# Tail of the last batch: feed-forward work split into halves and rows in attention order, on all five engines

A Trainium2 kernel in raw Bass, reviewed for correctness before it was run.

## The reference

~~~python
import numpy as np
import jax
import jax.numpy as jnp
def _softmax(x, axis=-1):
    return jax.nn.softmax(x, axis=axis)
def _gelu(x):
    return jax.nn.gelu(x, approximate=True)
def _silu(x):
    return jax.nn.silu(x)
def _sigmoid(x):
    return jax.nn.sigmoid(x)
def _layernorm(x, axis=-1, eps=1e-05):
    m = jnp.mean(x, axis=axis, keepdims=True)
    v = jnp.var(x, axis=axis, keepdims=True)
    return (x - m) / jnp.sqrt(v + eps)
def _scatter_add(tgt, idx, src, axis=0):
    return tgt.at[idx].add(src)
def _segment_sum(src, seg, n):
    return jax.ops.segment_sum(src, seg, n)
kernel_name = 'mk_lm_tower_d1_tok_ids2048_r4_d5cfec'
def setup_inputs(seed: int=0):
    np.random.seed(seed)
    _w = jnp.asarray
    def _rec_inputs():
        import jax
        import jax.numpy as jnp
        _rk = jax.random.key(seed)
        x = jax.random.randint(jax.random.fold_in(_rk, 1), (8, 512), 0, 12564, jnp.int32)
        return x
    x = _rec_inputs()
    def _L0_tok_setup():
        import jax, jax.numpy as jnp
        import numpy as np
        VOCAB = 50257
        EMBED_DIM = 512
        N_LAYERS = 2
        LOCAL_D = EMBED_DIM // 2 // N_LAYERS
        EMBD_D = EMBED_DIM - LOCAL_D * (2 * N_LAYERS - 1)
        KERNEL = 3
        B, T = (16, 512)
        def positional_encoding(max_len, d_model):
            depth = d_model // 2
            positions = jnp.arange(max_len, dtype=jnp.float32)[:, None]
            depths = jnp.arange(depth, dtype=jnp.float32)[None, :] / depth
            angle_rads = positions * (1.0 / 10000.0 ** depths)
            return jnp.concatenate([jnp.sin(angle_rads), jnp.cos(angle_rads)], axis=-1)
        def softpos_axis1(x, spos):
            n_subpos = spos.shape[0]
            m = x[:, :n_subpos, :]
            sel = jax.nn.softmax(m, axis=1)
            ext = jnp.einsum('bjt,jk->bkt', sel, spos)
            return jnp.concatenate([x, ext], axis=1)
        key = jax.random.key(seed)
        ks = jax.random.split(key, 6)
        return {'sequences': jax.random.randint(ks[0], (B, T), 0, VOCAB), 'emb_table': jax.random.normal(ks[1], (VOCAB, EMBD_D), dtype=jnp.float32), 'conv_w': jax.random.normal(ks[2], (LOCAL_D, EMBD_D, KERNEL), dtype=jnp.float32) * 0.05, 'conv_b': jax.random.normal(ks[3], (LOCAL_D,), dtype=jnp.float32) * 0.05, 'spos0': jax.random.normal(ks[4], (LOCAL_D, LOCAL_D), dtype=jnp.float32) * 0.05, 'spos1': jax.random.normal(ks[5], (LOCAL_D, LOCAL_D), dtype=jnp.float32) * 0.05}
    _L0_tok_all = _L0_tok_setup()
    _L0_tok_in = {k: v for k, v in _L0_tok_all.items() if k in ('emb_table', 'conv_w', 'conv_b', 'spos0', 'spos1')}
    del _L0_tok_all
    def _L0_attn_setup():
        import jax, jax.numpy as jnp
        import numpy as np
        HIDDEN = 512
        KEY = 512
        EPS = 1e-05
        key = jax.random.key(seed)
        k1, k2, k3 = jax.random.split(key, 3)
        B, S = (4, 512)
        x = jax.random.normal(k1, (B, S, HIDDEN), dtype=jnp.float32)
        bq = 1.0 / np.sqrt(HIDDEN)
        qkv = jax.random.uniform(k2, (HIDDEN, KEY * 3), minval=-bq, maxval=bq, dtype=jnp.float32)
        bo = 1.0 / np.sqrt(KEY)
        o_proj = jax.random.uniform(k3, (KEY, HIDDEN), minval=-bo, maxval=bo, dtype=jnp.float32)
        gamma = jnp.ones((HIDDEN,), dtype=jnp.float32)
        beta = jnp.zeros((HIDDEN,), dtype=jnp.float32)
        return {'x': x, 'qkv': qkv, 'o_proj': o_proj, 'gamma': gamma, 'beta': beta}
    _L0_attn_all = _L0_attn_setup()
    _L0_attn_in = {k: v for k, v in _L0_attn_all.items() if k in ('qkv', 'o_proj', 'gamma', 'beta')}
    del _L0_attn_all
    def _L0_ffn_setup():
        import jax, jax.numpy as jnp
        import numpy as np
        QMAX = 127.0
        QMIN = -128.0
        key = jax.random.key(seed)
        k1, k2, k3 = jax.random.split(key, 3)
        B, N, D, O = (4, 1024, 512, 512)
        x = jax.random.normal(k1, (B, N, D), dtype=jnp.float32)
        weight = jax.random.normal(k2, (O, D), dtype=jnp.float32)
        bias = jax.random.normal(k3, (O,), dtype=jnp.float32)
        return {'x': x, 'weight': weight, 'bias': bias}
    _L0_ffn_all = _L0_ffn_setup()
    _L0_ffn_in = {k: v for k, v in _L0_ffn_all.items() if k in ('weight', 'bias')}
    del _L0_ffn_all
    return {'x': x, 'L0_tok_emb_table': _L0_tok_in['emb_table'], 'L0_tok_conv_w': _L0_tok_in['conv_w'], 'L0_tok_conv_b': _L0_tok_in['conv_b'], 'L0_tok_spos0': _L0_tok_in['spos0'], 'L0_tok_spos1': _L0_tok_in['spos1'], 'L0_attn_qkv': _L0_attn_in['qkv'], 'L0_attn_o_proj': _L0_attn_in['o_proj'], 'L0_attn_gamma': _L0_attn_in['gamma'], 'L0_attn_beta': _L0_attn_in['beta'], 'L0_ffn_weight': _L0_ffn_in['weight'], 'L0_ffn_bias': _L0_ffn_in['bias']}
def reference(x, L0_tok_emb_table, L0_tok_conv_w, L0_tok_conv_b, L0_tok_spos0, L0_tok_spos1, L0_attn_qkv, L0_attn_o_proj, L0_attn_gamma, L0_attn_beta, L0_ffn_weight, L0_ffn_bias):
    import jax
    import jax.numpy as jnp
    def _L0_tok_ref(sequences, emb_table, conv_w, conv_b, spos0, spos1):
        import jax, jax.numpy as jnp
        import numpy as np
        VOCAB = 50257
        EMBED_DIM = 512
        N_LAYERS = 2
        LOCAL_D = EMBED_DIM // 2 // N_LAYERS
        EMBD_D = EMBED_DIM - LOCAL_D * (2 * N_LAYERS - 1)
        KERNEL = 3
        B, T = (16, 512)
        def positional_encoding(max_len, d_model):
            depth = d_model // 2
            positions = jnp.arange(max_len, dtype=jnp.float32)[:, None]
            depths = jnp.arange(depth, dtype=jnp.float32)[None, :] / depth
            angle_rads = positions * (1.0 / 10000.0 ** depths)
            return jnp.concatenate([jnp.sin(angle_rads), jnp.cos(angle_rads)], axis=-1)
        def softpos_axis1(x, spos):
            n_subpos = spos.shape[0]
            m = x[:, :n_subpos, :]
            sel = jax.nn.softmax(m, axis=1)
            ext = jnp.einsum('bjt,jk->bkt', sel, spos)
            return jnp.concatenate([x, ext], axis=1)
        seq_len = sequences.shape[1]
        x = emb_table[sequences] * jnp.sqrt(jnp.float32(EMBD_D))
        x = x + positional_encoding(seq_len, EMBD_D)[None]
        x = jnp.transpose(x, (0, 2, 1))
        dilation = 1
        x_pad = jnp.pad(x, ((0, 0), (0, 0), ((KERNEL - 1) * dilation, 0)))
        xc = jax.lax.conv_general_dilated(x_pad, conv_w, window_strides=(1,), padding='VALID', rhs_dilation=(dilation,), dimension_numbers=('NCH', 'OIH', 'NCH'))
        xc = xc + conv_b[None, :, None]
        y0 = softpos_axis1(x, spos0)
        y1 = softpos_axis1(xc, spos1)
        return jnp.concatenate([y0, y1], axis=1)
    def _L0_attn_ref(x, qkv, o_proj, gamma, beta):
        import jax, jax.numpy as jnp
        import numpy as np
        HIDDEN = 512
        KEY = 512
        EPS = 1e-05
        residual = x
        mu = jnp.mean(x, axis=-1, keepdims=True)
        var = jnp.mean((x - mu) ** 2, axis=-1, keepdims=True)
        x_norm = (x - mu) / jnp.sqrt(var + EPS) * gamma + beta
        q = x_norm @ qkv[:, :KEY]
        k = x_norm @ qkv[:, KEY:2 * KEY]
        v = x_norm @ qkv[:, 2 * KEY:]
        scale = 1.0 / jnp.sqrt(jnp.float32(KEY))
        scores = jnp.einsum('bsk,btk->bst', q, k) * scale
        S_len = x.shape[1]
        causal = jnp.tril(jnp.ones((S_len, S_len), dtype=bool))
        scores = jnp.where(causal[None], scores, -jnp.inf)
        attn = jax.nn.softmax(scores, axis=-1)
        out = attn @ v
        out = out @ o_proj
        return out + residual
    def _L0_ffn_ref(x, weight, bias):
        import jax, jax.numpy as jnp
        import numpy as np
        QMAX = 127.0
        QMIN = -128.0
        w_max = jnp.clip(jnp.max(jnp.abs(weight), axis=1, keepdims=True), 1e-08, None)
        w_scale = w_max / QMAX
        w_q = jnp.clip(jnp.round(weight / w_scale), QMIN, QMAX).astype(jnp.int8)
        w_scale = w_scale.squeeze(1).astype(jnp.float32)
        x_max = jnp.max(jnp.abs(x), axis=2, keepdims=True)
        x_scale = jnp.maximum(x_max / QMAX, 1e-12)
        x_q = jnp.clip(jnp.round(x / x_scale), QMIN, QMAX).astype(jnp.int8)
        acc = jnp.einsum('bnd,od->bno', x_q.astype(jnp.int32), w_q.astype(jnp.int32))
        y = acc.astype(jnp.float32) * x_scale.astype(jnp.float32) * w_scale[None, None, :]
        y = y + bias
        return y.astype(x.dtype)
    h = _L0_tok_ref(x, L0_tok_emb_table, L0_tok_conv_w, L0_tok_conv_b, L0_tok_spos0, L0_tok_spos1)
    h = h + _L0_attn_ref(_layernorm(h, axis=-1), L0_attn_qkv, L0_attn_o_proj, L0_attn_gamma, L0_attn_beta)
    h = h + _L0_ffn_ref(_layernorm(h, axis=-1), L0_ffn_weight, L0_ffn_bias)
    return h
_drawn_inputs = setup_inputs
def setup_inputs(seed=0):
    import zlib
    import numpy as np
    out = dict(_drawn_inputs(seed))
    spreads = {'L0_attn_gamma': (1.0, 0.6), 'L0_attn_beta': (0.0, 0.369)}
    factors = {'L0_tok_conv_b': 7.64}
    for name, (base, spread) in spreads.items():
        noise = np.random.default_rng([zlib.crc32(name.encode()), seed]).standard_normal(out[name].shape)
        drawn = base * np.exp(spread * noise) if base else spread * noise
        out[name] = jnp.asarray(drawn.astype(out[name].dtype))
    for name, factor in factors.items():
        out[name] = (out[name] * factor).astype(out[name].dtype)
    return out
~~~

## The kernel before

This version passed the check below.

Parts that the change does not touch are left out, as marked.

~~~python
from contextlib import ExitStack
import numpy as np
import concourse.bass as bass
from concourse import mybir
F32 = mybir.dt.float32
F32R = mybir.dt.float32r
BF16 = mybir.dt.bfloat16
I32 = mybir.dt.int32
U32 = mybir.dt.uint32
ALU = mybir.AluOpType
ACT = mybir.ActivationFunctionType
AX_X = mybir.AxisListType.X
P = 128
B = 8
T = 512
E = 128
NT = 4
TAPS = 3
PAD = TAPS - 1
EPS = 1e-5
QMAX = 127.0
ROUND = 12582912.0
MASKED = -3.0e38
EMB_SCALE = float(np.sqrt(np.float32(E)))
QK_SCALE = float(np.float32(1.0) / np.sqrt(np.float32(T)))
ROW_ORDER = (3, 2, 1, 0)
PT_AT = (0, 1, 3, 6)
S_BANK = (1, 0, 1, 0)
LN_STEPS = 10
def is_first(b):
    return isinstance(b, int) and b == 0
def flat(x):
    return x[:, :, :].rearrange("p a b -> p (a b)")
def program(nc, x_idx, emb, pos, conv_w, conv_b, spos0, spos1, wq_t, wk_t, wv_t, wo, gamma, beta,
            ffn_w, ffn_b, out):
    with ExitStack() as ctx:
        def sb(name, shape, dt=F32):
            return ctx.enter_context(nc.sbuf_tensor(name, shape, dt))
        def sem(name):
            return ctx.enter_context(nc.semaphore(name))
        idx_all = sb("idx_all", [P, B * NT], I32)
        idx_cur = sb("idx_cur", [P, NT], I32)
        pos_sb = sb("pos_sb", [P, NT, E])
        ident = sb("ident", [P, P])
        ident_bf = sb("ident_bf", [P, P], BF16)
# ... lines 46 to 113 left out
        acc = [ctx.enter_context(nc.psum_tensor(f"acc{i}", [P, T], F32)) for i in range(4)]
        tok = [ctx.enter_context(nc.psum_tensor(f"tok{i}", [P, T], F32)) for i in range(2)]
        tr = [ctx.enter_context(nc.psum_tensor(f"tr{i}", [P, T], F32)) for i in range(2)]
# ... lines 117 to 183 left out
        def steps(eng, step):
# ... lines 185 to 187 left out
            step(B - 1, ffn=True, token=False)
        def lone_wait(eng, semaphore, value):
            eng.wait_ge(semaphore, value)
            eng.sem_inc(passed[eng], 1)
        @block.sync
        def _(sp):
            sp.dma_start(idx_all[:, :], x_idx).then_inc(loads["idx"], 16)
            sp.dma_start(raw_q[:, :, :], wq_t.rearrange("(c p) n -> p c n", p=P)).then_inc(loads["wq"], 16)
            sp.dma_start(pos_sb[:, :, :], pos.rearrange("(j p) e -> p j e", p=P)).then_inc(loads["pos"], 16)
            sp.dma_start(conv_f[:, :, :], conv_w).then_inc(loads["small_w"], 16)
            sp.dma_start(conv_bias[:, :], conv_b.rearrange("(p a) -> p a", a=1)).then_inc(loads["small_w"], 16)
            sp.dma_start(spos_f[:, 0, :], spos0).then_inc(loads["small_w"], 16)
            sp.dma_start(spos_f[:, 1, :], spos1).then_inc(loads["small_w"], 16)
            sp.dma_start(gam[:, :], gamma).then_inc(loads["small_w"], 16)
            sp.dma_start(bet[:, :], beta).then_inc(loads["small_w"], 16)
            sp.wait_ge(gathered, 64)
            for name, dst, src in (("wk", raw_k, wk_t), ("wv", raw_v, wv_t),
                                   ("wo", raw_o, wo), ("ffn_w", raw_f, ffn_w)):
                sp.dma_start(dst[:, :, :], src.rearrange("(c p) n -> p c n", p=P)).then_inc(loads[name], 16)
            sp.dma_start(fb_bc[:, :], ffn_b.rearrange("(a n) -> a n", a=1).to_broadcast([P, T]))\
              .then_inc(loads["ffn_b"], 16)
            def store(b):
                for i in range(NT):
                    sp.wait_ge(out_ready, b * NT + (i + 1))
                    sp.dma_start(out[b, i * P:(i + 1) * P, :], f[:, i, :]).then_inc(stored, 16)
            with sp.Fori(0, B) as b:
                store(b)
            sp.wait_ge(stored, B * NT * 16)
        @block.gpsimd
        def _(pool):
            pool.memset(ident[:, :], 0.0).then_inc(consts, 1)
            pool.memset(mask_f, 0.0).then_inc(consts, 1)
            pool.memset(ones[:, :], 1.0).then_inc(consts, 1)
            pool.memset(round_c[:, :], ROUND).then_inc(consts, 1)
            pool.memset(minus_half[:, :], -0.5).then_inc(consts, 1)
            pool.wait_ge(consts, 5)
            pool.affine_select(out=ident[:, :], in_=ident[:, :], compare_op=ALU.not_equal, fill=1.0,
                               base=0, pattern=[[-1, P]], channel_multiplier=1).then_inc(consts, 1)
            pool.affine_select(out=mask_f, in_=mask_f, compare_op=ALU.is_ge, fill=MASKED,
                               base=0, pattern=[[-1, P]], channel_multiplier=1).then_inc(consts, 1)
            pool.memset(x_hi[:, 0:PAD].bitcast(F32), 0.0).then_inc(pads, 1)
            pool.memset(x_lo[:, 0:PAD].bitcast(F32), 0.0).then_inc(pads, 1)
            pool.wait_ge(loads["idx"], 16)
            def gather(b):
                if not is_first(b):
                    pool.wait_ge(gathered, b * 64)
                    pool.wait_ge(xs_ready, b)
                pool.tensor_copy(idx_cur[:, :], idx_all[:, bass.ts(b, NT)]).then_inc(idx_copied, 1)
                for j in range(NT):
                    lone_wait(pool, idx_copied, b + 1)
                    pool.indirect_dma_start(
                        xg[:, j, :], None, emb,
                        bass.IndirectOffsetOnAxis(ap=idx_cur[:, j:j + 1].bitcast(U32), axis=0))\
                        .then_inc(gathered, 16)
            def ln_constants(t):
                n = t * LN_STEPS
                m, v = mv_h[:, :, 0], mv_h[:, :, 1]
                lone_wait(pool, h_stats, t * 8 + 8)
                pool.tensor_scalar(ve, v, 1.0, EPS, ALU.mult, ALU.add).then_inc(ln_step, 1)
                pool.wait_ge(ln_step, n + 1)
                pool.tensor_tensor(r1, ve, minus_half[:, :], ALU.pow).then_inc(ln_step, 1)
                pool.wait_ge(ln_step, n + 2)
                pool.tensor_tensor(r1sq, r1, r1, ALU.mult).then_inc(ln_step, 1)
                pool.wait_ge(ln_step, n + 3)
                pool.tensor_tensor(vr, v, r1sq, ALU.mult).then_inc(ln_step, 1)
                lone_wait(pool, ln_step, n + 4)
                pool.tensor_scalar(vre, vr, 1.0, EPS, ALU.mult, ALU.add).then_inc(ln_step, 1)
                pool.wait_ge(ln_step, n + 5)
                pool.tensor_tensor(r2, vre, minus_half[:, :], ALU.pow).then_inc(ln_step, 1)
                pool.wait_ge(ln_step, n + 6)
                pool.tensor_tensor(scale_z, r1, r2, ALU.mult).then_inc(ln_step, 1)
                if not is_first(t):
                    lone_wait(pool, u_ready, t * NT)
                pool.tensor_scalar(scale_u, r1, 1.0, 1.0, ALU.mult, ALU.add).then_inc(ln_step, 1)
                pool.tensor_tensor(mr, m, r1, ALU.mult).then_inc(ln_step, 1)
                lone_wait(pool, ln_step, n + 9)
                pool.tensor_scalar(bias_u, mr, -1.0, 0.0, ALU.mult, ALU.add).then_inc(ln_step, 1)
            def ffn_constants(b):
                lone_wait(pool, f_stats, b * 8 + 8)
                pool.tensor_scalar(fneg, mv_f[:, :, 0], -1.0, 0.0, ALU.mult, ALU.add).then_inc(f_step, 1)
                pool.tensor_scalar(fve, mv_f[:, :, 1], 1.0, EPS, ALU.mult, ALU.add).then_inc(f_step, 1)
                pool.wait_ge(f_step, b * 3 + 2)
                pool.tensor_tensor(fr, fve, minus_half[:, :], ALU.pow).then_inc(f_step, 1)
            def add_bias(b):
                for i in range(NT):
                    pool.wait_ge(h2_ready, b * NT + (i + 1))
                    pool.tensor_tensor(h2b[:, i, :], h2[:, i, :], fb_bc[:, :], ALU.add).then_inc(h2b_ready, 1)
            def add_out(b):
                for i in range(NT):
                    pool.wait_ge(f_ready, b * NT + (i + 1))
                    pool.wait_ge(h2b_ready, b * NT + (i + 1))
                    pool.tensor_tensor(f[:, i, :], f[:, i, :], h2b[:, i, :], ALU.add).then_inc(out_ready, 1)
            def zt_lo_part(t):
                for j in range(NT):
                    pool.wait_ge(zt_hi, t * NT + (j + 1))
                    pool.tensor_tensor(zt_lo_sb[:, j, :], zt[:, j, :], zt_hi_sb[:, j, :].bitcast(F32),
                                       ALU.subtract).then_inc(zt_lo, 1)
            def step(b, ffn, token, rows):
                if ffn:
                    ffn_constants(b - 1)
                if rows:
                    gather(b + 2)
                if ffn:
                    add_bias(b - 1)
                if token:
                    ln_constants(b + 1)
                if ffn:
                    add_out(b - 1)
                if token:
                    zt_lo_part(b + 1)
            gather(0)
            gather(1)
            ln_constants(0)
            pool.wait_ge(loads["ffn_b"], 16)
            step(0, ffn=False, token=True, rows=True)
            with pool.Fori(1, B - 2) as b:
                step(b, ffn=True, token=True, rows=True)
            step(B - 2, ffn=True, token=True, rows=False)
            step(B - 1, ffn=True, token=False, rows=False)
            ffn_constants(B - 1)
            add_bias(B - 1)
            add_out(B - 1)
        @block.scalar
        def _(act):
            def copy(dst, src):
                return act.activation(dst, src, ACT.Copy)
            def exp_rows(t, n, src):
                for j in range(NT):
                    ins = act.activation(ex[:, j, :], src[:, j, :], ACT.Exp, bias=nmx[:, j:j + 1],
                                         accum_out=esum[:, j:j + 1])
                ins.then_inc(tok_exp, 1)
            def tok_x_exp(t):
                act.wait_ge(tok_max, t * 2 + 1)
                if not is_first(t):
                    act.wait_ge(tok_ps, t * 7)
                exp_rows(t, 0, xs)
            def tok_x(t):
                act.wait_ge(tok_ps, t * 7 + 1)
# ... lines 326 to 328 left out
                copy(h[:, 0, :], tok[0][:, :])
                copy(x_hi[:, PAD:], tok[0][:, :]).then_inc(x_split_hi, 1)
            def tok_sel(t, n):
                act.wait_ge(tok_ps, t * 7 + (2, 6)[n])
                copy(sel_hi[:, :], tok[1][:, :]).then_inc(sel_split_hi, 1)
            def tok_conv(t):
                act.wait_ge(tok_ps, t * 7 + 3)
                act.activation(h[:, 2, :], tok[0][:, :], ACT.Identity, bias=conv_bias[:, 0:1]).then_inc(h_tile, 1)
            def tok_ext0(t):
                act.wait_ge(tok_ps, t * 7 + 4)
                copy(h[:, 1, :], tok[1][:, :]).then_inc(h_tile, 1)
            def tok_conv_exp(t):
                act.wait_ge(tok_max, t * 2 + 2)
                exp_rows(t, 1, tok[0][:, :].rearrange("p (j e) -> p j e", j=NT))
            def tok_ext1(t):
                act.wait_ge(tok_ps, t * 7 + 7)
                copy(h[:, 3, :], tok[0][:, :]).then_inc(h_tile, 1)
            def product_hi(b, stage, j):
                dst, ps, hi = (qt_hi_sb, q_ps, q_hi) if stage == "Q" else (v_hi_sb, v_ps, v_hi)
                act.wait_ge(ps, b * NT + (j + 1))
                copy(dst[:, j, :], acc[j][:, :]).then_inc(hi, 1)
            def zt_full_part(t, j):
                act.wait_ge(zt_ps, t * NT + (j + 1))
                act.activation(zt[:, j, :], tr[j % 2][:, :], ACT.Identity, bias=bet[:, j:j + 1],
                               scale=gam[:, j:j + 1]).then_inc(zt_full, 1)
            def qt_copy(b, j):
                act.wait_ge(qt_ps, b * NT + (j + 1))
                copy(q_t[:, j, :], tr[j % 2][:, :].bitcast(BF16)[:, 0:T]).then_inc(qt_ready, 1)
            def softmax_exp(b, n):
                i = ROW_ORDER[n]
                act.wait_ge(s_max, b * NT + (n + 1))
                act.activation(prob[:, i, 0:(i + 1) * P], tok[S_BANK[n]][:, 0:(i + 1) * P], ACT.Exp,
                               bias=nrow[:, i:i + 1], accum_out=rsum[:, i:i + 1]).then_inc(p_exp, 1)
            def pt_hi_part(b, n):
                i = ROW_ORDER[n]
# ... lines 364 to 366 left out
            def residual(t, after_h2):
                act.wait_ge(ln_step, t * LN_STEPS + LN_STEPS)
                if after_h2:
                    act.wait_ge(h2_ready, t * NT)
                for j in range(NT):
                    act.activation(u[:, j, :], h[:, j, :], ACT.Identity, bias=bias_u[:, j:j + 1],
# ... lines 373 to 384 left out
            def step(b, ffn, token):
# ... lines 386 to 433 left out
                if token:
                    residual(b + 1, True)
            def projection_hi(name, raw, dst):
                act.wait_ge(loads[name], 16)
                for j in range(NT):
                    copy(dst[:, j, :], raw[:, j, :]).then_inc(raw_hi, 1)
            def qk_copy(j):
                act.wait_ge(wprod_ps, j + 1)
                act.activation(h2b[:, j, :], acc[j][:, :], ACT.Copy, scale=QK_SCALE).then_inc(prod_copied, 1)
            def vo_hi_part(j):
                act.wait_ge(wprod_ps, NT + j + 1)
                copy(vo_hi[:, j, :], acc[j][:, :]).then_inc(prod_copied, 1)
            act.wait_ge(consts, 7)
            act.wait_ge(loads["small_w"], 16 * 6)
# ... lines 448 to 455 left out
            tok_conv_exp(0)
            qk_copy(1)
            tok_sel(0, 1)
            qk_copy(2)
            projection_hi("wv", raw_v, wv_hi)
            tok_ext1(0)
            qk_copy(3)
            act.wait_ge(wprod_ps, NT)
            projection_hi("wo", raw_o, v_hi_sb)
            vo_hi_part(0)
            vo_hi_part(1)
            for j in range(NT):
                zt_full_part(0, j)
            vo_hi_part(2)
            vo_hi_part(3)
            act.wait_ge(raw_lo, 16)
            residual(0, False)
            steps(act, step)
            centre(B - 1)
            round_rows(B - 1, range(NT))
            for j in range(NT):
                qt_copy(B - 1, j)
        @block.tensor
        def _(pe):
            def split_product(out_ap, parts, masked=False, late=None):
                lhs_lo = [(l[1], r[0]) for l, r in parts]
                rhs_lo = [(l[0], r[1]) for l, r in parts]
                lows = rhs_lo + lhs_lo if late and late[0] == "lhs" else lhs_lo + rhs_lo
                terms = [(l[0], r[0]) for l, r in parts] + lows
                for n, (l, r) in enumerate(terms):
                    if late and n == 2 * len(parts):
                        pe.wait_ge(late[1], late[2])
                    last = n == len(terms) - 1
                    ins = pe.matmul(out_ap, l, r, start=(n == 0), stop=(last and not masked))
                return ins
            def tok_x(t):
                pe.wait_ge(xs_ready, t + 1)
                for j in range(NT):
                    ins = pe.transpose(tok[0][:, j * P:(j + 1) * P], xs[:, j, :], ident[:, :])
                ins.then_inc(tok_ps, 1)
            def tok_sel(t, n):
                pe.wait_ge(tok_norm, t * 2 + n + 1)
                if n == 1:
                    pe.wait_ge(h_tile, t * 3 + 2)
                for j in range(NT):
                    ins = pe.transpose(tok[1][:, j * P:(j + 1) * P], ex[:, j, :], ident[:, :])
                ins.then_inc(tok_ps, 1)
            def tok_conv(t):
                pe.wait_ge(x_split_lo, t + 1)
# ... lines 505 to 513 left out
            def tok_conv_t(t):
                pe.wait_ge(h_tile, t * 3 + 1)
                for j in range(NT):
                    ins = pe.transpose(tok[0][:, j * P:(j + 1) * P], h[:, 2, j * P:(j + 1) * P], ident[:, :])
                ins.then_inc(tok_ps, 1)
            def q_tile(b, j):
                pe.wait_ge(zt_hi, b * NT + NT)
                if not is_first(b):
                    pe.wait_ge(h2_ready, (b - 1) * NT + (j + 1))
                split_product(acc[j][:, :],
                              [((qk_hi[:, c, j * P:(j + 1) * P], qk_lo[:, c, j * P:(j + 1) * P]),
# ... lines 525 to 543 left out
            def z_t(t, j):
# ... lines 545 to 547 left out
                for i in range(NT):
                    ins = pe.transpose(tr[j % 2][:, i * P:(i + 1) * P], z[:, i, j * P:(j + 1) * P], ident[:, :])
                ins.then_inc(zt_ps, 1)
            def p_t(b, n):
                i = ROW_ORDER[n]
# ... lines 553 to 556 left out
                for k in range(i + 1):
                    ins = pe.transpose(tok[S_BANK[n]][:, k * P:(k + 1) * P], prob[:, i, k * P:(k + 1) * P],
                                       ident[:, :])
                ins.then_inc(pt_ps, 1)
            def attend(b, n):
                i = ROW_ORDER[n]
                a = PT_AT[i]
                pe.wait_ge(pt_hi, b * NT + (n + 1))
                if n == 0:
                    pe.wait_ge(v_lo, b * NT + NT)
                if not is_first(b):
                    pe.wait_ge(f_ready, (b - 1) * NT + (n + 1))
                split_product(acc[n][:, :],
                              [((pt_hi_sb[:, a + k, :], pt_lo_sb[:, a + k, :]),
                                (v_hi_sb[:, k, :], v_lo_sb[:, k, :])) for k in range(i + 1)],
                              late=("lhs", pt_lo, b * NT + (n + 1))).then_inc(o_ps, 1)
            def q_transposes(b, tiles):
                for j in tiles:
                    pe.wait_ge(q_ready, b * NT + NT)
                    if j >= 2:
                        pe.wait_ge(qt_ready, b * NT + (j - 1))
                    dst = tr[j % 2][:, :].bitcast(BF16)
                    for i in range(NT):
                        ins = pe.transpose(dst[:, i * P:(i + 1) * P], q_bf[:, i, j * P:(j + 1) * P], ident_bf[:, :])
                    ins.then_inc(qt_ps, 1)
            def feed_forward(b, last=False):
                for i in range(NT):
                    pe.wait_ge(qt_ready, b * NT + NT)
                    if last:
                        pe.wait_ge(h2_ready, b * NT + (i + 1))
                    else:
                        pe.wait_ge(v_lo, (b + 1) * NT + (i + 1))
                    for j in range(NT):
                        ins = pe.matmul(acc[i][:, :], q_t[:, j, i * P:(i + 1) * P], w_t[:, j, :],
                                        start=(j == 0), stop=(j == NT - 1))
                    ins.then_inc(f_ps, 1)
            def weight_transposes():
                for j in range(NT):
                    pe.wait_ge(w_quant, NT)
                    if j >= 2:
                        pe.wait_ge(w_done, j - 1)
                    else:
                        pe.wait_ge(zt_full, NT)
                    dst = tr[j % 2][:, :].bitcast(BF16)
                    for i in range(NT):
                        ins = pe.transpose(dst[:, i * P:(i + 1) * P], q_bf[:, i, j * P:(j + 1) * P], ident_bf[:, :])
                    ins.then_inc(w_ps, 1)
                pe.wait_ge(w_done, 3)
                pe.wait_ge(w_stats, 4)
                pe.matmul(tr[0][:, :], ones[:, :], ws_diag,
                          start=True, stop=True).then_inc(w_ps, 1)
                pe.wait_ge(w_done, 5)
            def step(b, ffn, token):
# ... lines 610 to 651 left out
                for n in range(1, NT):
                    attend(b, n)
            def weights_product(half, j):
                pe.wait_ge(raw_lo, 8 * half + 8)
                if half:
                    pe.wait_ge(prod_split, j + 1)
                cols = slice(j * P, (j + 1) * P)
                parts = [((wv_hi[:, c, cols], wv_lo[:, c, cols]), (v_hi_sb[:, c, :], v_lo_sb[:, c, :])) if half else
                         ((v_hi_sb[:, c, cols], v_lo_sb[:, c, cols]), (qt_hi_sb[:, c, :], qt_lo_sb[:, c, :]))
                         for c in range(NT)]
                split_product(acc[j][:, :], parts).then_inc(wprod_ps, 1)
            pe.wait_ge(consts, 7)
            pe.wait_ge(pads, 2)
            pe.wait_ge(split_ready, 6)
            tok_x(0)
            tok_sel(0, 0)
            tok_conv(0)
            weights_product(0, 0)
            tok_ext(0, 0)
            tok_conv_t(0)
            weights_product(0, 1)
            tok_sel(0, 1)
            weights_product(0, 2)
            tok_ext(0, 1)
            weights_product(0, 3)
            weights_product(1, 0)
            weights_product(1, 1)
            for j in range(NT):
                z_t(0, j)
            weights_product(1, 2)
            weights_product(1, 3)
            pe.wait_ge(prod_split, 8)
            steps(pe, step)
            q_transposes(B - 1, range(NT))
            feed_forward(B - 1, last=True)
        @block.vector
        def _(dve):
            def sub(dst, full, hi):
                return dve.tensor_tensor(dst, full, hi.bitcast(F32), ALU.subtract)
            def spread(x):
                return x.unsqueeze(2).to_broadcast([P, NT, E])
            def tok_xs(t):
                dve.wait_ge(gathered, t * 64 + 64)
                if not is_first(t):
                    dve.wait_ge(tok_ps, (t - 1) * 7 + 1)
                dve.scalar_tensor_tensor(out=flat(xs), in0=flat(xg), scalar=EMB_SCALE, in1=flat(pos_sb),
                                         op0=ALU.mult, op1=ALU.add).then_inc(xs_ready, 1)
                dve.wait_ge(xs_ready, t + 1)
                dve.tensor_reduce(nmx[:, :], xs[:, :, :], AX_X, ALU.max, negate=True).then_inc(tok_max, 1)
            def tok_softmax(t, n):
                dve.wait_ge(tok_exp, t * 2 + n + 1)
                dve.reciprocal(ersum[:, :], esum[:, :]).then_inc(tok_rec, 1)
                dve.wait_ge(tok_rec, t * 2 + n + 1)
                dve.tensor_tensor(ex[:, :, :], ex[:, :, :], spread(ersum[:, :]), ALU.mult).then_inc(tok_norm, 1)
            def tok_x(t):
                dve.wait_ge(x_split_hi, t + 1)
# ... lines 708 to 711 left out
            def tok_conv_max(t):
                dve.wait_ge(tok_ps, t * 7 + 5)
                dve.tensor_reduce(nmx[:, :], tok[0][:, :].rearrange("p (j e) -> p j e", j=NT), AX_X, ALU.max,
                                  negate=True).then_inc(tok_max, 1)
            def h_statistics(t, tiles):
                for j in tiles:
# ... lines 718 to 722 left out
            def h_moments(t):
                lone_wait(dve, h_stats, t * 8 + NT)
                for j in range(NT):
                    dve.bn_aggr(mv_h[:, j, :], st_h[:, j, :]).then_inc(h_stats, 1)
            def normalise(t):
                dve.wait_ge(ln_step, t * LN_STEPS + 7)
                if is_first(t):
                    dve.wait_ge(split_ready, 6)
                for j in range(NT):
                    dve.tensor_scalar(z[:, j, :], h[:, j, :], mv_h[:, j, 0:1], scale_z[:, j:j + 1],
                                      ALU.subtract, ALU.mult).then_inc(z_ready, 1)
            def product_lo(b, stage, j):
                hi, lo, hi_ready, lo_ready = ((qt_hi_sb, qt_lo_sb, q_hi, q_lo) if stage == "Q" else
                                              (v_hi_sb, v_lo_sb, v_hi, v_lo))
                dve.wait_ge(hi_ready, b * NT + (j + 1))
                sub(lo[:, j, :], acc[j][:, :], hi[:, j, :]).then_inc(lo_ready, 1)
            def row_max(b, n):
                i = ROW_ORDER[n]
                dve.wait_ge(s_ps, b * NT + (n + 1))
                dve.tensor_reduce(nrow[:, i:i + 1], tok[S_BANK[n]][:, 0:(i + 1) * P], AX_X, ALU.max,
                                  negate=True).then_inc(s_max, 1)
            def row_reciprocal(b):
                dve.wait_ge(p_exp, b * NT + NT)
                dve.reciprocal(rrec[:, :], rsum[:, :]).then_inc(p_rec, 1)
            def zt_hi_part(t, j):
                dve.wait_ge(zt_full, t * NT + (j + 1))
# ... lines 749 to 766 left out
            def h2_statistics(b, n):
                dve.wait_ge(h2_ready, b * NT + (n + 1))
                i = ROW_ORDER[n]
                dve.bn_stats(st_f[:, i, :], h2[:, i, :]).then_inc(f_stats, 1)
            def h2_moments(b):
                lone_wait(dve, f_stats, b * 8 + NT)
                for i in range(NT):
                    dve.bn_aggr(mv_f[:, i, :], st_f[:, i, :]).then_inc(f_stats, 1)
            def quant_max(b):
                for i in range(NT):
                    dve.wait_ge(y_ready, b * NT + (i + 1))
                    dve.tensor_reduce(amax[:, i:i + 1], y[:, i, :], AX_X, ALU.max, apply_absolute_value=True)\
                       .then_inc(f_scale, 1)
            def quant_scale(b):
                dve.wait_ge(f_scale, b * 8 + 4)
                dve.wait_ge(f_step, b * 3 + 3)
                dve.tensor_tensor(fra, fr, amax, ALU.mult).then_inc(f_scale, 1)
                dve.wait_ge(f_scale, b * 8 + 5)
                if not is_first(b):
                    dve.wait_ge(f_ready, b * NT)
                dve.tensor_scalar(fxs, fra, 1.0 / QMAX, 1e-12, ALU.mult, ALU.max).then_inc(f_scale, 1)
                dve.wait_ge(f_scale, b * 8 + 6)
                dve.reciprocal(fxr, fxs).then_inc(f_scale, 1)
                dve.wait_ge(f_scale, b * 8 + 7)
                dve.tensor_tensor(finv, fr, fxr, ALU.mult).then_inc(f_scale, 1)
            def quantise(b, tiles):
                for i in tiles:
                    dve.wait_ge(rounded, b * NT + (i + 1))
                    dve.tensor_scalar(q_bf[:, i, :], y[:, i, :], ROUND, None, ALU.subtract).then_inc(q_ready, 1)
            def dequantise(b):
                for i in range(NT):
                    dve.wait_ge(f_ps, b * NT + (i + 1))
                    if not is_first(b):
                        dve.wait_ge(stored, b * 64)
                    dve.scalar_tensor_tensor(out=f[:, i, :], in0=acc[i][:, :],
                                             scalar=fxs[:, i:i + 1], in1=ws_bc[:, :], op0=ALU.mult,
                                             op1=ALU.mult).then_inc(f_ready, 1)
            def weight_scales():
                dve.wait_ge(loads["ffn_w"], 16)
                dve.tensor_reduce(wmax[:, :], raw_f[:, :, :], AX_X, ALU.max, apply_absolute_value=True)\
                   .then_inc(w_stats, 1)
                dve.wait_ge(w_stats, 1)
                dve.tensor_scalar(wscale[:, :], wmax[:, :], 1e-8, 1.0 / QMAX, ALU.max, ALU.mult).then_inc(w_stats, 1)
                dve.wait_ge(w_stats, 2)
                dve.reciprocal(wrecip[:, :], wscale[:, :]).then_inc(w_stats, 1)
                dve.wait_ge(raw_lo, 2 * NT)
                for j in range(NT):
                    ins = dve.tensor_scalar(ws_diag[:, j * P:(j + 1) * P], ident[:, :], wscale[:, j:j + 1], None, ALU.mult)
                ins.then_inc(w_stats, 1)
            def weight_quantised(tiles):
                dve.wait_ge(w_stats, 3)
                for j in tiles:
                    dve.tensor_scalar(raw_f[:, j, :], raw_f[:, j, :], wrecip[:, j:j + 1], ROUND,
                                      ALU.mult, ALU.add).then_inc(w_rounded, 1)
                for j in tiles:
                    dve.wait_ge(w_rounded, j + 1)
                    dve.tensor_scalar(q_bf[:, j, :], raw_f[:, j, :], ROUND, None, ALU.subtract).then_inc(w_quant, 1)
            def weight_copies():
                for j in range(NT):
                    dve.wait_ge(w_ps, j + 1)
                    dve.tensor_copy(w_t[:, j, :], tr[j % 2][:, :].bitcast(BF16)[:, 0:T]).then_inc(w_done, 1)
                dve.wait_ge(w_ps, NT + 1)
                dve.tensor_copy(ws_bc[:, :], tr[0][:, :]).then_inc(w_done, 1)
            def step(b, ffn, token):
                if token:
                    tok_xs(b + 1)
                product_lo(b, "Q", 0)
                if token:
                    tok_softmax(b + 1, 0)
                product_lo(b, "Q", 1)
                if token:
                    tok_x(b + 1)
                if ffn:
                    quant_max(b - 1)
                product_lo(b, "Q", 2)
                if token:
                    tok_sel(b + 1, 0)
                    h_statistics(b + 1, (0,))
                if ffn:
                    quant_scale(b - 1)
                else:
                    weight_scales()
# ... lines 849 to 875 left out
                    weight_copies()
                if token:
                    normalise(b + 1)
                for n in range(NT):
                    row_max(b, n)
                row_reciprocal(b)
                if token:
                    zt_hi_part(b + 1, 0)
                    zt_hi_part(b + 1, 1)
                pt_lo_part(b, 0)
                pt_lo_part(b, 1)
                if token:
                    zt_hi_part(b + 1, 2)
                    zt_hi_part(b + 1, 3)
                residual_sum(b, 0)
                pt_lo_part(b, 2)
                pt_lo_part(b, 3)
                h2_statistics(b, 0)
                for n in range(1, NT):
                    residual_sum(b, n)
                    h2_statistics(b, n)
                h2_moments(b)
            def projection_lo(k, raw, hi, lo):
                for j in range(NT):
                    dve.wait_ge(raw_hi, k * NT + j + 1)
                    sub(lo[:, j, :], raw[:, j, :], hi[:, j, :]).then_inc(raw_lo, 1)
            def qk_split(j):
                dve.wait_ge(prod_copied, j + 1)
                dve.tensor_copy(qk_hi[:, j, :], h2b[:, j, :]).then_inc(qk_hi_ready, 1)
                dve.wait_ge(qk_hi_ready, j + 1)
                sub(qk_lo[:, j, :], h2b[:, j, :], qk_hi[:, j, :]).then_inc(prod_split, 1)
            def vo_lo_part(j):
                dve.wait_ge(prod_copied, NT + j + 1)
                sub(vo_lo[:, j, :], acc[j][:, :], vo_hi[:, j, :]).then_inc(prod_split, 1)
            dve.wait_ge(loads["small_w"], 16 * 6)
            dve.wait_ge(consts, 7)
            dve.tensor_copy(conv_hi[:, :, :], conv_f[:, :, :]).then_inc(split_ready, 1)
            dve.tensor_copy(spos_hi[:, :, :], spos_f[:, :, :]).then_inc(split_ready, 1)
            dve.tensor_copy(ident_bf[:, :], ident[:, :]).then_inc(split_ready, 1)
            dve.tensor_copy(mask_bf[:, :], mask_f).then_inc(split_ready, 1)
            dve.wait_ge(split_ready, 2)
# ... lines 917 to 930 left out
            qk_split(1)
            tok_sel(0, 1)
            qk_split(2)
            projection_lo(2, raw_v, wv_hi, wv_lo)
            h_statistics(0, (3,))
            h_moments(0)
            qk_split(3)
            projection_lo(3, raw_o, v_hi_sb, v_lo_sb)
            normalise(0)
            vo_lo_part(0)
            vo_lo_part(1)
            for j in range(NT):
                zt_hi_part(0, j)
                dve.wait_ge(zt_hi, j + 1)
                sub(zt_lo_sb[:, j, :], zt[:, j, :], zt_hi_sb[:, j, :]).then_inc(zt_lo, 1)
            vo_lo_part(2)
            vo_lo_part(3)
            steps(dve, step)
            quant_max(B - 1)
            quant_scale(B - 1)
            quantise(B - 1, range(NT))
            dequantise(B - 1)
_INPUTS = ("x_idx", "emb", "pos", "conv_w", "conv_b", "spos0", "spos1", "wq_t", "wk_t", "wv_t", "wo",
           "gamma", "beta", "ffn_w", "ffn_b")
def positions():
    f = np.float32
    half = E // 2
    depth = np.arange(half, dtype=f) / f(half)
    rate = f(1.0) / np.power(10000.0, depth.astype(np.float64)).astype(f)
    angle = (np.arange(T, dtype=f)[:, None] * rate[None, :]).astype(np.float64)
    return np.concatenate([np.sin(angle), np.cos(angle)], axis=-1).astype(f)
def by_partition(v):
    return np.ascontiguousarray(np.asarray(v).reshape(NT, P).T)
def kernel(x, L0_tok_emb_table, L0_tok_conv_w, L0_tok_conv_b, L0_tok_spos0, L0_tok_spos1, L0_attn_qkv,
           L0_attn_o_proj, L0_attn_gamma, L0_attn_beta, L0_ffn_weight, L0_ffn_bias):
    import concourse.bacc as bacc
    from concourse.bass_utils import run_bass_kernel_spmd
    qkv = np.asarray(L0_attn_qkv)
    ids = np.asarray(x).reshape(B, NT, P).transpose(2, 0, 1).reshape(P, B * NT)
    values = dict(
# ... lines 971 to 978 left out
    for name in _INPUTS:
        a = np.ascontiguousarray(values[name])
        arrays[f"in_{name}"] = a
        args.append(nc.dram_tensor(f"in_{name}", a.shape, mybir.dt.from_np(a.dtype), kind="ExternalInput").ap())
    out = nc.dram_tensor("out", (B, T, T), F32, kind="ExternalOutput").ap()
# ... lines 984 to 987 left out
~~~

## The change

The last batch has no following batch to hide its feed-forward tail, so its layer-norm statistics, quantisation, matmuls and stores are pipelined at a finer grain. Statistics and scales are computed for two halves, `HALVES = (slice(2, 4), slice(0, 2))`. Centring, rounding, transposing, multiplying, dequantising and storing then go row by row in `ROW_ORDER`, the order in which attention finishes them. The steady-state batches keep their existing schedule.

~~~diff
--- before.py
+++ after.py
@@ -23,8 +23,9 @@
 MASKED = -3.0e38
 EMB_SCALE = float(np.sqrt(np.float32(E)))
 QK_SCALE = float(np.float32(1.0) / np.sqrt(np.float32(T)))
 ROW_ORDER = (3, 2, 1, 0)
+HALVES = (slice(2, 4), slice(0, 2))
 PT_AT = (0, 1, 3, 6)
 S_BANK = (1, 0, 1, 0)
 LN_STEPS = 10
 def is_first(b):
@@ -209,10 +210,13 @@
             def store(b):
                 for i in range(NT):
                     sp.wait_ge(out_ready, b * NT + (i + 1))
                     sp.dma_start(out[b, i * P:(i + 1) * P, :], f[:, i, :]).then_inc(stored, 16)
-            with sp.Fori(0, B) as b:
+            with sp.Fori(0, B - 1) as b:
                 store(b)
+            for n, i in enumerate(ROW_ORDER):
+                sp.wait_ge(out_ready, (B - 1) * NT + (n + 1))
+                sp.dma_start(out[B - 1, i * P:(i + 1) * P, :], f[:, i, :]).then_inc(stored, 16)
             sp.wait_ge(stored, B * NT * 16)
         @block.gpsimd
         def _(pool):
             pool.memset(ident[:, :], 0.0).then_inc(consts, 1)
@@ -303,8 +307,21 @@
             with pool.Fori(1, B - 2) as b:
                 step(b, ffn=True, token=True, rows=True)
             step(B - 2, ffn=True, token=True, rows=False)
             step(B - 1, ffn=True, token=False, rows=False)
+            for half, rows in enumerate(HALVES):
+                lone_wait(pool, f_stats, (B - 1) * 8 + 4 * half + 4)
+                pool.tensor_scalar(fneg[:, rows], mv_f[:, rows, 0], -1.0, 0.0, ALU.mult, ALU.add).then_inc(f_step, 1)
+                pool.tensor_scalar(fve[:, rows], mv_f[:, rows, 1], 1.0, EPS, ALU.mult, ALU.add).then_inc(f_step, 1)
+                pool.wait_ge(f_step, (B - 1) * 3 + 3 * half + 2)
+                pool.tensor_tensor(fr[:, rows], fve[:, rows], minus_half[:, rows], ALU.pow).then_inc(f_step, 1)
+            for n, i in enumerate(ROW_ORDER):
+                pool.wait_ge(h2_ready, (B - 1) * NT + (n + 1))
+                pool.tensor_tensor(h2b[:, i, :], h2[:, i, :], fb_bc[:, :], ALU.add).then_inc(h2b_ready, 1)
+            for n, i in enumerate(ROW_ORDER):
+                pool.wait_ge(f_ready, (B - 1) * NT + (n + 1))
+                pool.wait_ge(h2b_ready, (B - 1) * NT + (n + 1))
+                pool.tensor_tensor(f[:, i, :], f[:, i, :], h2b[:, i, :], ALU.add).then_inc(out_ready, 1)
             ffn_constants(B - 1)
             add_bias(B - 1)
             add_out(B - 1)
         @block.scalar
@@ -470,12 +487,29 @@
             vo_hi_part(3)
             act.wait_ge(raw_lo, 16)
             residual(0, False)
             steps(act, step)
-            centre(B - 1)
-            round_rows(B - 1, range(NT))
-            for j in range(NT):
-                qt_copy(B - 1, j)
+            def last_round(n):
+                i = ROW_ORDER[n]
+                act.wait_ge(f_scale, (B - 1) * 8 + 6 * (n // 2) + 6)
+                act.activation(y[:, i, :], y[:, i, :], ACT.Identity, bias=round_c[:, 0:1],
+                               scale=finv[:, i:i + 1]).then_inc(rounded, 1)
+            def last_qt_copy(n):
+                i = ROW_ORDER[n]
+                act.wait_ge(qt_ps, (B - 1) * NT + (n + 1))
+                copy(q_t[:, :, i * P:(i + 1) * P],
+                     tr[n % 2][:, :].bitcast(BF16)[:, 0:T].rearrange("p (j c) -> p j c", j=NT)).then_inc(qt_ready, 1)
+            for n, i in enumerate(ROW_ORDER):
+                act.wait_ge(f_step, (B - 1) * 3 + 3 * (n // 2) + 1)
+                act.activation(y[:, i, :], h2[:, i, :], ACT.Identity, bias=fneg[:, i:i + 1]).then_inc(y_ready, 1)
+            last_round(0)
+            last_round(1)
+            last_qt_copy(0)
+            last_round(2)
+            last_qt_copy(1)
+            last_round(3)
+            last_qt_copy(2)
+            last_qt_copy(3)
         @block.tensor
         def _(pe):
             def split_product(out_ap, parts, masked=False, late=None):
                 lhs_lo = [(l[1], r[0]) for l, r in parts]
@@ -578,15 +612,12 @@
                     dst = tr[j % 2][:, :].bitcast(BF16)
                     for i in range(NT):
                         ins = pe.transpose(dst[:, i * P:(i + 1) * P], q_bf[:, i, j * P:(j + 1) * P], ident_bf[:, :])
                     ins.then_inc(qt_ps, 1)
-            def feed_forward(b, last=False):
+            def feed_forward(b):
                 for i in range(NT):
                     pe.wait_ge(qt_ready, b * NT + NT)
-                    if last:
-                        pe.wait_ge(h2_ready, b * NT + (i + 1))
-                    else:
-                        pe.wait_ge(v_lo, (b + 1) * NT + (i + 1))
+                    pe.wait_ge(v_lo, (b + 1) * NT + (i + 1))
                     for j in range(NT):
                         ins = pe.matmul(acc[i][:, :], q_t[:, j, i * P:(i + 1) * P], w_t[:, j, :],
                                         start=(j == 0), stop=(j == NT - 1))
                     ins.then_inc(f_ps, 1)
@@ -681,10 +712,22 @@
             weights_product(1, 2)
             weights_product(1, 3)
             pe.wait_ge(prod_split, 8)
             steps(pe, step)
-            q_transposes(B - 1, range(NT))
-            feed_forward(B - 1, last=True)
+            for n, i in enumerate(ROW_ORDER):
+                pe.wait_ge(q_ready, (B - 1) * NT + (n + 1))
+                if n >= 2:
+                    pe.wait_ge(qt_ready, (B - 1) * NT + (n - 1))
+                dst = tr[n % 2][:, :].bitcast(BF16)
+                for j in range(NT):
+                    ins = pe.transpose(dst[:, j * P:(j + 1) * P], q_bf[:, i, j * P:(j + 1) * P], ident_bf[:, :])
+                ins.then_inc(qt_ps, 1)
+                pe.wait_ge(qt_ready, (B - 1) * NT + (n + 1))
+                pe.wait_ge(h2_ready, (B - 1) * NT + (n + 1))
+                for j in range(NT):
+                    ins = pe.matmul(acc[n][:, :], q_t[:, j, i * P:(i + 1) * P], w_t[:, j, :],
+                                    start=(j == 0), stop=(j == NT - 1))
+                ins.then_inc(f_ps, 1)
         @block.vector
         def _(dve):
             def sub(dst, full, hi):
                 return dve.tensor_tensor(dst, full, hi.bitcast(F32), ALU.subtract)
@@ -826,8 +869,40 @@
                     dve.wait_ge(w_ps, j + 1)
                     dve.tensor_copy(w_t[:, j, :], tr[j % 2][:, :].bitcast(BF16)[:, 0:T]).then_inc(w_done, 1)
                 dve.wait_ge(w_ps, NT + 1)
                 dve.tensor_copy(ws_bc[:, :], tr[0][:, :]).then_inc(w_done, 1)
+            def last_moments(half):
+                lone_wait(dve, f_stats, (B - 1) * 8 + 4 * half + 2)
+                for i in range(NT)[HALVES[half]]:
+                    dve.bn_aggr(mv_f[:, i, :], st_f[:, i, :]).then_inc(f_stats, 1)
+            def last_max(n):
+                i = ROW_ORDER[n]
+                dve.wait_ge(y_ready, (B - 1) * NT + (n + 1))
+                dve.tensor_reduce(amax[:, i:i + 1], y[:, i, :], AX_X, ALU.max, apply_absolute_value=True)\
+                   .then_inc(f_scale, 1)
+            def last_scale(half):
+                n, rows = (B - 1) * 8 + 6 * half, HALVES[half]
+                dve.wait_ge(f_scale, n + 2)
+                dve.wait_ge(f_step, (B - 1) * 3 + 3 * half + 3)
+                dve.tensor_tensor(fra[:, rows], fr[:, rows], amax[:, rows], ALU.mult).then_inc(f_scale, 1)
+                dve.wait_ge(f_scale, n + 3)
+                dve.wait_ge(f_ready, (B - 1) * NT)
+                dve.tensor_scalar(fxs[:, rows], fra[:, rows], 1.0 / QMAX, 1e-12, ALU.mult, ALU.max)\
+                   .then_inc(f_scale, 1)
+                dve.wait_ge(f_scale, n + 4)
+                dve.reciprocal(fxr[:, rows], fxs[:, rows]).then_inc(f_scale, 1)
+                dve.wait_ge(f_scale, n + 5)
+                dve.tensor_tensor(finv[:, rows], fr[:, rows], fxr[:, rows], ALU.mult).then_inc(f_scale, 1)
+            def last_quantise(n):
+                i = ROW_ORDER[n]
+                dve.wait_ge(rounded, (B - 1) * NT + (n + 1))
+                dve.tensor_scalar(q_bf[:, i, :], y[:, i, :], ROUND, None, ALU.subtract).then_inc(q_ready, 1)
+            def last_dequantise(n):
+                i = ROW_ORDER[n]
+                dve.wait_ge(f_ps, (B - 1) * NT + (n + 1))
+                dve.wait_ge(stored, (B - 1) * 64)
+                dve.scalar_tensor_tensor(out=f[:, i, :], in0=acc[n][:, :], scalar=fxs[:, i:i + 1],
+                                         in1=ws_bc[:, :], op0=ALU.mult, op1=ALU.mult).then_inc(f_ready, 1)
             def step(b, ffn, token):
                 if token:
                     tok_xs(b + 1)
                 product_lo(b, "Q", 0)
@@ -890,12 +965,22 @@
                 residual_sum(b, 0)
                 pt_lo_part(b, 2)
                 pt_lo_part(b, 3)
                 h2_statistics(b, 0)
-                for n in range(1, NT):
-                    residual_sum(b, n)
-                    h2_statistics(b, n)
-                h2_moments(b)
+                residual_sum(b, 1)
+                h2_statistics(b, 1)
+                if not token:
+                    last_moments(0)
+                residual_sum(b, 2)
+                h2_statistics(b, 2)
+                if not token:
+                    last_max(0)
+                residual_sum(b, 3)
+                h2_statistics(b, 3)
+                if token:
+                    h2_moments(b)
+                else:
+                    last_moments(1)
             def projection_lo(k, raw, hi, lo):
                 for j in range(NT):
                     dve.wait_ge(raw_hi, k * NT + j + 1)
                     sub(lo[:, j, :], raw[:, j, :], hi[:, j, :]).then_inc(raw_lo, 1)
@@ -945,12 +1030,20 @@
                 sub(zt_lo_sb[:, j, :], zt[:, j, :], zt_hi_sb[:, j, :]).then_inc(zt_lo, 1)
             vo_lo_part(2)
             vo_lo_part(3)
             steps(dve, step)
-            quant_max(B - 1)
-            quant_scale(B - 1)
-            quantise(B - 1, range(NT))
-            dequantise(B - 1)
+            last_max(1)
+            last_scale(0)
+            last_max(2)
+            last_max(3)
+            last_quantise(0)
+            last_scale(1)
+            last_quantise(1)
+            last_quantise(2)
+            last_dequantise(0)
+            last_quantise(3)
+            for n in range(1, NT):
+                last_dequantise(n)
 _INPUTS = ("x_idx", "emb", "pos", "conv_w", "conv_b", "spos0", "spos1", "wq_t", "wk_t", "wv_t", "wo",
            "gamma", "beta", "ffn_w", "ffn_b")
 def positions():
     f = np.float32
~~~

## The check

The check is the build for the chip, then a run in the instruction-level simulator with its race detector on. The run must end, and the outputs must be finite and agree with the reference within bounds. The ways it can end:

A. it passes
B. a data race: two accesses to the same memory (SBUF, PSUM or DRAM) that nothing orders, a PSUM bank conflict among them
C. a semaphore race: a wait that different increments can meet, or an increment or clear that is not ordered with a wait and can change what the wait sees
D. deadlock or hang: instructions wait on each other for ever, whether the build finds the cycle, the simulator stops, or the run times out
E. NaN or inf turns up in an output or on the way
F. wrong values: finite, but they differ from the reference by more than the check allows
G. a read of memory that was never written or still holds another tile's data, or an access out of bounds
H. the build refuses the kernel: no space, an operand or instruction that the hardware rules do not allow, or a check of the builder such as low-precision accumulation
I. the chip stops the program with an error

## The review, before the run

Numbers use B = 8 and NT = 4, so the last batch starts at `f_stats` 56, `f_scale` 56, `f_step` 21, and 28 for each four-per-batch semaphore.

**Checked and found consistent**
- `f_stats`: two `bn_stats` reach 58, and `last_moments(0)` waits for 58 and reaches 60, which Pool's first half awaits. The second half runs 62, then 64. `slice(2, 4)` matches rows 3 and 2.
- `f_step`: Pool's new halves give 22, 23, 24 and 25, 26, 27. ACT waits for 22 and 25, and DVE for 24 and 27.
- `f_scale`: two maxima reach 58 and `last_scale(0)` reaches 62, which the first `last_round` calls await. Two more maxima reach 64, and `last_scale(1)` reaches 68, matching `6 * (n // 2) + 6`.
- Deadlock: `last_max(0)` inside the DVE step needs ACT's first centring, which needs only Pool's first half. ACT's `last_round(2)` follows `last_qt_copy(0)`, which needs only `last_quantise(0)`, and DVE issues that before `last_scale(1)`. No cycle appears in the visible code.
- PSUM: `acc[n]` is reused after `h2_ready` 28+n+1, when the residual has read it. `tr[n % 2]` is reused after `qt_ready` 28+n-1.
- Layout: `q_t[:, :, i * P:(i + 1) * P]` takes the transposes of row i with chunk j outermost, which is what the matmul reads.
- Stores: `sp.Fori(0, B - 1)` covers batches 0 to 6, and four row stores follow. The total of 512 on `stored` is right. `last_dequantise` waits for 448, so the previous batch has left `f`.

**Least trusted: the end of the Pool program**
The new Pool loops do constants, bias addition and output addition for B-1. The old calls still stand directly after them:

`ffn_constants(B - 1)`, `add_bias(B - 1)`, `add_out(B - 1)`.

The preceding `step(B - 1, ffn=True, token=False, rows=False)` handles batch B-2, so these calls are a second pass over B-1. Every wait in them is already satisfied and orders nothing new:
- In `ffn_constants`, `pool.wait_ge(f_step, b * 3 + 2)` asks for 23 while the new code has already reached 27. `fve` is rewritten and then read by the `pow` with no wait covering that write. Elsewhere this kernel always waits on such Pool read-after-write pairs.
- In `add_out`, `h2b_ready` 29 to 32 was met by the first pass, so the read of the rewritten `h2b` is not ordered by its own increment (33 to 36).
- In `add_out`, `pool.tensor_tensor(f[:, i, :], f[:, i, :], h2b[:, i, :], ALU.add)` writes `f` again. Waits on `f_ready` 29 to 32 pass at once.

The last item meets the stores. SP issues `sp.dma_start(out[B - 1, i * P:(i + 1) * P, :], f[:, i, :])` as `out_ready` reaches 29 to 32, all in the first pass. Each DMA reads `f[:, i, :]` until its `stored` increment. Pool never waits on `stored`, and SP's final wait signals nothing back to Pool. The DMA read of `f` and Pool's second write of `f` are therefore unordered. The Trainium skill's DMA page says completion is known only from the full semaphore increment, and Pool does not look at it.

Timing may let the DMAs finish first, because four [128, 512] bias additions come before the second output addition. The stored numbers could then be right. If the write won, a row would hold the dequantised product plus twice `h2b`. The race detector judges ordering, so lucky timing does not help.

A semaphore race is less likely: `f_step`, `h2b_ready` and `out_ready` each have Pool as their only incrementer, so extra counts only run ahead. Shapes and slices look legal, and no unwritten memory is read.

Chances: A 3%, B 89%, C 3%, D 1%, E 0%, F 3%, G 0%, H 1%, I 0%.

Forecast: B

## The result

The version failed with a data race.

~~~text
RaceCondition: Single-core race (core 0)
READ(fsm) without proper synchronization with prior op WRITE(fsm) which is Pool instruction #255, but this READ is only synchronized with Pool instructions through #249.
Prior Instruction I-523 :  PL TensorScalarPtr out=[dt.float32@fsm_set:[[40, 128], [1, 4]]] in=[dt.float32@mv_f_set+1:[[8, 128], [2, 4]], 1, 0.00001] op0=AluOpType.mult reverse0=False op1=AluOpType.add reverse1=False apply_transpose=False is_tensor_scalar_addr=False is_scalar_tensor_tensor=False is_tensor_tensor_scan=False negate_second_output=False  update:S[f_step]++1
Current Instruction I-525 :  PL TensorTensor wait:S[f_step]>=23 out=[dt.float32@fsm_set+4:[[40, 128], [1, 4]]] in=[dt.float32@fsm_set:[[40, 128], [1, 4]], dt.float32@minus_half_set:[[4, 128], [1, 4]]] op=AluOpType.pow  update:S[f_step]++1
~~~

## The repair

A later version passed the same check. Against the failing version:

~~~diff
--- before.py
+++ after.py
@@ -315,21 +315,18 @@
                 pool.wait_ge(f_step, (B - 1) * 3 + 3 * half + 2)
                 pool.tensor_tensor(fr[:, rows], fve[:, rows], minus_half[:, rows], ALU.pow).then_inc(f_step, 1)
             for n, i in enumerate(ROW_ORDER):
                 pool.wait_ge(h2_ready, (B - 1) * NT + (n + 1))
                 pool.tensor_tensor(h2b[:, i, :], h2[:, i, :], fb_bc[:, :], ALU.add).then_inc(h2b_ready, 1)
             for n, i in enumerate(ROW_ORDER):
                 pool.wait_ge(f_ready, (B - 1) * NT + (n + 1))
                 pool.wait_ge(h2b_ready, (B - 1) * NT + (n + 1))
                 pool.tensor_tensor(f[:, i, :], f[:, i, :], h2b[:, i, :], ALU.add).then_inc(out_ready, 1)
-            ffn_constants(B - 1)
-            add_bias(B - 1)
-            add_out(B - 1)
         @block.scalar
         def _(act):
             def copy(dst, src):
                 return act.activation(dst, src, ACT.Copy)
             def exp_rows(t, n, src):
                 for j in range(NT):
                     ins = act.activation(ex[:, j, :], src[:, j, :], ACT.Exp, bias=nmx[:, j:j + 1],
                                          accum_out=esum[:, j:j + 1])
                 ins.then_inc(tok_exp, 1)
~~~

## Why

The fault is that the end of the Pool program handles batch B-1 twice. The change added Pool loops for the last batch but left the old calls directly after them: `ffn_constants(B - 1)`, `add_bias(B - 1)`, `add_out(B - 1)`.

**The counts.** Each batch before the last adds three to `f_step`. `step(B - 1, ffn=True, token=False, rows=False)` still handles batch B-2, so `f_step` stands at 7 * 3 = 21 when the new code starts.
- The first half of the new code raises it to 22 (`fneg`), 23 (`fve`) and 24 (`fr`).
- The second half raises it to 25, 26 and 27.
- The leftover `ffn_constants(B - 1)` raises it to 28 with `fneg` and to 29 with `fve`.
- It then runs `pool.wait_ge(f_step, b * 3 + 2)`, which asks for 7 * 3 + 2 = 23.

The first half's `fve` met 23 long before. A wait covering the rewrite of `fve` would have had to ask for 29. The `pow` that reads `fve` is therefore ordered after the first-pass write but not after the write just in front of it.

**How the message identifies this call.** I-523 is the TensorScalarPtr with `0.00001`, reading `mv_f_set+1:[[8, 128], [2, 4]]`. That is the `fve` line at full width. I-525 is the `pow` with `wait:S[f_step]>=23`, reading `fsm_set:[[40, 128], [1, 4]]`.

The first half of the new code also waits for 23, but its operands are two columns wide. Among the `ffn_constants` calls, only b = 7 gives 23, and the call inside `step(B - 1, ...)` has b = 6 and gives 20. So the pair is the leftover call. The checker says that the read is ordered only "through #249" while the write is #255.

**The other two leftover calls.** `add_bias(B - 1)` rewrites `h2b`. `add_out(B - 1)` then reads it behind `h2b_ready` 29 to 32, counts that the first pass had already reached.

`add_out` also adds `h2b` into `f` a second time. SP may still be reading `f` for the four row stores, and Pool does not wait on `stored` there. By the code these accesses are unordered too, but the run stopped at the earlier pair and reported neither.

**The repair.** It deletes the three calls and nothing else.
- Removing `ffn_constants(B - 1)` removes both instructions in the message.
- Removing the other two calls removes the repeated bias addition and the repeated output addition.

This is a cure and not a silencing. The work was redundant, because the new loops already produce `fneg`, `fve`, `fr`, `h2b` and the output, and ACT, DVE, SP and Pool itself consume those. All counts that other engines await are reached in the first pass. The passing run shows that nothing else in the change needed mending for this check.

Deleting only `ffn_constants(B - 1)` would remove the reported pair (not run). By the code, the `h2b` pair and the `f` write beside the stores would still be unordered. The runs do not show what the output would have been had the failing version run to its end.

## On a chip

The reported pair could hardly change a value: the second `fve` write puts down the same numbers from the same `mv_f`, and no later instruction in the printed code uses the second `fr`. The leftover `add_out` could do harm, because a store still reading `f` could pick up `h2b` added twice, and the DMA page of the Trainium skill ties completion to the full semaphore increment, which Pool never awaits there. Whether the stores would finish first is a matter of timing that nothing shown settles.

## The review in hindsight

The letter and the cause were both right. The deciding step was reading past the new Pool loops to "The old calls still stand directly after them" and then counting `f_step`: the old wait "asks for 23 while the new code has already reached 27". The sentence that `fve` is "rewritten and then read by the `pow` with no wait covering that write" is the very pair that the tool reported.

One flaw is emphasis. The review built its main argument on the store DMA reading `f` against Pool's second write. That conflict comes later in Pool order than the `fve` pair, which it had listed first. In code order the `fve` pair is the first of the three and needs no argument about timing.

## What to carry to other kernels

When a specialised tail replaces a general call, check that the general call is gone on every engine, not only on most of them. Here ACT, PE and DVE lost their old calls and Pool kept its own. A repeated call with an absolute semaphore target is not protected by its own wait: if nothing cleared the semaphore in between, the first pass has already met the target, so compare each wait with the count actually reached at that point. Count the increments through the end of each engine's program, since such leftovers can stand in its last lines.
